# A change to a kernel

A Trainium2 kernel in Tile. Each change is traced through the code before it is run; then its result is given, and at the end why.

## The inputs

From the reference program:

~~~python
kernel_name = 'mk_recurrent_d1_jaxref_r4_57a778'
~~~

The reference program's inputs, by name, type and shape:

~~~text
L0_attn_x: float32 [16, 512, 256]
L0_attn_ln0_w: float32 [256]
L0_attn_ln0_b: float32 [256]
L0_attn_ln1_w: float32 [256]
L0_attn_ln1_b: float32 [256]
L0_attn_ln2_w: float32 [256]
L0_attn_ln2_b: float32 [256]
L0_attn_time_decay: float32 [256]
L0_attn_time_first: float32 [256]
L0_attn_tmk: float32 [256]
L0_attn_tmv: float32 [256]
L0_attn_tmr: float32 [256]
L0_attn_Wk: float32 [256, 256]
L0_attn_Wv: float32 [256, 256]
L0_attn_Wr: float32 [256, 256]
L0_attn_Wo: float32 [256, 256]
L0_attn_cmk: float32 [256]
L0_attn_cmr: float32 [256]
L0_attn_Wfk: float32 [1024, 256]
L0_attn_Wfr: float32 [256, 256]
L0_attn_Wfv: float32 [256, 1024]
L0_ffn_Wg: float32 [256, 8]
L0_ffn_W1: float32 [8, 256, 512]
L0_ffn_W2: float32 [8, 512, 256]
~~~

## The kernel

This version passes the check below.

~~~python
from contextlib import ExitStack
import concourse.bass as bass
import concourse.tile as tile
from concourse import mybir
from concourse.masks import make_identity
from concourse._compat import with_exitstack
F32 = mybir.dt.float32
I32 = mybir.dt.int32
AF = mybir.ActivationFunctionType
ALU = mybir.AluOpType
AX = mybir.AxisListType
PSUM = bass.MemoryType.PSUM
EPS = 1e-5
P = 128
VECS = ["ln1_w", "ln1_b", "ln2_w", "ln2_b", "time_decay", "time_first", "tmk", "tmv", "tmr", "cmk", "cmr"]
@with_exitstack
def rwkv_times_moe_kernel(ctx: ExitStack, tc: tile.TileContext, a, out: bass.AP):
    nc = tc.nc
    x = a["x"]
    B, T, C = x.shape
    E = a["Wg"].shape[1]
    F = a["W1"].shape[2]
    H = a["WfkT"].shape[1]
    NJ = T // P
    NC = C // P
    NF = F // P
    NH = H // P
    NT = B * NJ
    CAP = max(1, B * T // E)
    assert B * E == P and NC == 2 and NF == 4 and NH == 8 and T == 512
    const = ctx.enter_context(tc.tile_pool(name="const", bufs=1))
    work = ctx.enter_context(tc.tile_pool(name="work", bufs=1))
    pp_tr = ctx.enter_context(tc.tile_pool(name="pp_tr", bufs=2, space=PSUM))
    pp_mm = ctx.enter_context(tc.tile_pool(name="pp_mm", bufs=3, space=PSUM))
    pp_ot = ctx.enter_context(tc.tile_pool(name="pp_ot", bufs=2, space=PSUM))
    pp_sm = ctx.enter_context(tc.tile_pool(name="pp_sm", bufs=1, space=PSUM))
    ident = const.tile([P, P], F32, name="ident")
    make_identity(nc, ident)
    eps_t = const.tile([P, 1], F32, name="eps_t")
    nc.vector.memset(eps_t, EPS)
    lag = const.tile([P, P], I32, name="lag")
    nc.gpsimd.iota(lag, [[1, P]], base=0, channel_multiplier=-1)
    same = const.tile([P, P], F32, name="same")
    before = const.tile([P, P], F32, name="before")
    lagm = const.tile([P, P], I32, name="lagm")
    nc.vector.tensor_single_scalar(lagm, lag, E - 1, ALU.bitwise_and)
    nc.vector.tensor_scalar(same, lagm, 0.0, None, ALU.is_equal)
    nc.vector.tensor_scalar(before, lag, 0.0, None, ALU.is_gt)
    nc.vector.tensor_tensor(before, before, same, ALU.mult)
    order = const.tile([P, E], F32, name="order")
    for e in range(E):
        nc.vector.memset(order[:, e : e + 1], float(E - e))
    wg = const.tile([P, NC, E], F32, name="wg")
    nc.sync.dma_start(wg, a["Wg"].rearrange("(c p) e -> p c e", p=P))
    NV = len(VECS)
    rows = const.tile([NV * NC, P], F32, name="rows")
    for i, n in enumerate(VECS):
        nc.scalar.dma_start(rows[i * NC : (i + 1) * NC, :], a[n].rearrange("(c p) -> c p", p=P))
    ln0w = const.tile([P, C], F32, name="ln0w")
    ln0b = const.tile([P, C], F32, name="ln0b")
    nc.scalar.dma_start(ln0w, a["ln0_w"].partition_broadcast(P))
    nc.scalar.dma_start(ln0b, a["ln0_b"].partition_broadcast(P))
    cols = const.tile([P, NV * NC], F32, name="cols")
    ps_c = pp_sm.tile([P, NV * NC], F32, tag="sm", name="ps_c")
    nc.tensor.transpose(ps_c, rows, ident[: NV * NC, : NV * NC])
    nc.vector.tensor_copy(cols, ps_c)
    rest = const.tile([P, NV * NC], F32, name="rest")
    nc.vector.tensor_scalar(rest, cols, -1.0, 1.0, ALU.mult, ALU.add)
    i_td = VECS.index("time_decay") * NC
    wcol = const.tile([P, NC], F32, name="wcol")
    nc.scalar.activation(wcol, cols[:, i_td : i_td + NC], AF.Exp)
    nc.vector.tensor_scalar(wcol, wcol, -1.0, None, ALU.mult)
    def col(name, h, of=cols):
        i = VECS.index(name) * NC + h
        return of[:, i : i + 1]
    def weight(name, n_in, n_out):
        t = const.tile([P, n_in, n_out], F32, name=f"{name}_sb")
        nc.gpsimd.dma_start(t, a[name].rearrange("(c p) o -> p c o", p=P))
        return t
    wk = weight("WkT", NC, C)
    wv = weight("WvT", NC, C)
    wr = weight("WrT", NC, C)
    wo = weight("WoT", NC, C)
    wfk = weight("WfkT", NC, H)
    wfr = weight("WfrT", NC, C)
    wfv = weight("WfvT", NH, C)
    w1 = const.tile([P, E, NC, F], F32, name="w1_sb")
    w2 = const.tile([P, E, NF, C], F32, name="w2_sb")
    for e in range(E):
        nc.gpsimd.dma_start(w1[:, e], a["W1"][e].rearrange("(c p) f -> p c f", p=P))
        nc.gpsimd.dma_start(w2[:, e], a["W2"][e].rearrange("(c p) d -> p c d", p=P))
    mv_all = const.tile([P, NT, 2], F32, name="mv_all")
    rs_all = const.tile([P, NT], F32, name="rs_all")
    prob = const.tile([P, NT, E], F32, name="prob")
    gate = const.tile([P, NT, E], F32, name="gate")
    def load_x(b, name):
        t = work.tile([P, NJ, C], F32, tag="x", bufs=2, name=f"{name}{b}")
        nc.sync.dma_start(t, x[b].rearrange("(j p) c -> p j c", p=P))
        return t
    def ln_stats(src, mv, rs, name):
        st = work.tile([P, NJ, 6], F32, tag="st", bufs=2, name=f"st_{name}")
        for j in range(NJ):
            nc.vector.bn_stats(st[:, j, :], src[:, j, :])
        for j in range(NJ):
            nc.vector.bn_aggr(mv[:, j, :], st[:, j, :])
        sd = work.tile([P, NJ], F32, tag="sd", bufs=2, name=f"sd_{name}")
        nc.scalar.activation(sd, mv[:, :, 1], AF.Sqrt, bias=eps_t)
        nc.vector.reciprocal(rs, sd)
    def normalize(dst, src, mv, rs):
        for j in range(NJ):
            nc.vector.tensor_scalar(
                dst[:, j, :], src[:, j, :], mv[:, j, 0:1], rs[:, j : j + 1], ALU.subtract, ALU.mult
            )
    def transposed(src, h, name):
        ps = pp_tr.tile([P, T], F32, tag="tr", name=f"{name}_{h}")
        for j in range(NJ):
            nc.tensor.transpose(ps[:, j * P : (j + 1) * P], src[:, j, h * P : (h + 1) * P], ident)
        return ps
    def normalized_x(b, xt, name):
        g = slice(b * NJ, (b + 1) * NJ)
        xn = work.tile([P, NJ, C], F32, tag="tok", bufs=2, name=f"xn_{name}{b}")
        normalize(xn, xt, mv_all[:, g, :], rs_all[:, g])
        xnT = work.tile([P, NC, T], F32, tag="xnT", bufs=2, name=f"xnT_{name}{b}")
        for h in range(NC):
            ps = transposed(xn, h, f"xnps_{name}{b}")
            nc.any.tensor_copy(xnT[:, h, :], ps)
        return xn, xnT
    for b in range(B):
        g = slice(b * NJ, (b + 1) * NJ)
        xt = load_x(b, "xa")
        ln_stats(xt, mv_all[:, g, :], rs_all[:, g], f"a{b}")
        _, xnT = normalized_x(b, xt, "a")
        lg = pp_sm.tile([P, NJ, E], F32, tag="sm", name=f"lg{b}")
        for j in range(NJ):
            for h in range(NC):
                nc.tensor.matmul(
                    lg[:, j, :], lhsT=xnT[:, h, j * P : (j + 1) * P], rhs=wg[:, h, :],
                    start=(h == 0), stop=(h == NC - 1),
                )
        nc.vector.tensor_copy(prob.rearrange("p (j b) e -> p j b e", b=B)[:, :, b, :], lg)
    def over_e(t):
        return t[:, :, None].to_broadcast([P, NT, E])
    def route():
        buf = work.tile([P, 4, T], F32, tag="act", bufs=3, name="route_buf")
        red = work.tile([P, NT], F32, tag="red", name="red")
        nc.vector.tensor_reduce(red, prob, AX.X, ALU.max)
        nc.vector.tensor_tensor(prob, prob, over_e(red), ALU.subtract)
        nc.scalar.activation(prob, prob, AF.Exp)
        nc.vector.tensor_reduce(red, prob, AX.X, ALU.add)
        nc.vector.reciprocal(red, red)
        nc.vector.tensor_tensor(prob, prob, over_e(red), ALU.mult)
        pe = buf[:, 0, :]
        ps = pp_tr.tile([P, T], F32, tag="tr", name="ps_pe")
        for j in range(NJ):
            nc.tensor.transpose(ps[:, j * P : (j + 1) * P], prob[:, j * B : (j + 1) * B, :], ident)
        nc.vector.tensor_copy(pe, ps)
        junk = buf[:, 1, :]
        thr = const.tile([P, 1], I32, name="thr")
        nc.vector.memset(thr, 0)
        for bit in range(29, -1, -1):
            cand = work.tile([P, 1], I32, tag="cand", bufs=2, name=f"cand{bit}")
            cnt = work.tile([P, 1], F32, tag="cnt", bufs=2, name=f"cnt{bit}")
            enough = work.tile([P, 1], I32, tag="enough", bufs=2, name=f"enough{bit}")
            nc.vector.tensor_single_scalar(cand, thr, 1 << bit, ALU.bitwise_or)
            nc.vector.tensor_scalar(junk, pe, cand.bitcast(F32), None, ALU.is_ge, ALU.add, accum_out=cnt)
            total = pp_sm.tile([P, 1], F32, tag="sm", name=f"total{bit}")
            nc.tensor.matmul(total, lhsT=same, rhs=cnt, start=True, stop=True)
            nc.vector.tensor_scalar(enough, total, float(CAP), None, ALU.is_ge)
            nc.vector.copy_predicated(thr, enough, cand)
        thr_f = thr.bitcast(F32)
        gt = buf[:, 1, :]
        eq = buf[:, 2, :]
        n_gt = work.tile([P, 1], F32, tag="n_gt", name="n_gt")
        n_eq = work.tile([P, 1], F32, tag="n_eq", name="n_eq")
        nc.vector.tensor_scalar(gt, pe, thr_f, None, ALU.is_gt, ALU.add, accum_out=n_gt)
        nc.vector.tensor_scalar(eq, pe, thr_f, None, ALU.is_equal, ALU.add, accum_out=n_eq)
        room = work.tile([P, 1], F32, tag="room", name="room")
        tot = pp_sm.tile([P, 1], F32, tag="sm", name="tot_gt")
        nc.tensor.matmul(tot, lhsT=same, rhs=n_gt, start=True, stop=True)
        nc.vector.tensor_scalar(room, tot, -1.0, float(CAP), ALU.mult, ALU.add)
        prior = work.tile([P, 1], F32, tag="prior", name="prior")
        tot2 = pp_sm.tile([P, 1], F32, tag="sm", name="tot_eq")
        nc.tensor.matmul(tot2, lhsT=before, rhs=n_eq, start=True, stop=True)
        nc.vector.tensor_copy(prior, tot2)
        rank = buf[:, 3, :]
        nc.vector.tensor_tensor_scan(rank, eq, eq, prior, ALU.add, ALU.max)
        nc.vector.scalar_tensor_tensor(eq, rank, room, eq, ALU.is_le, ALU.mult)
        nc.vector.tensor_tensor(gt, gt, eq, ALU.add)
        sel = buf[:, 2, :].rearrange("p (t e) -> p t e", e=E)
        ps2 = pp_tr.tile([P, T], F32, tag="tr", name="ps_sel")
        for j in range(NJ):
            nc.tensor.transpose(ps2[:, j * P : (j + 1) * P], gt[:, j * P : (j + 1) * P], ident)
        nc.vector.tensor_copy(buf[:, 2, :], ps2)
        anys = work.tile([P, NT], F32, tag="red", name="anys")
        nc.vector.tensor_reduce(anys, sel, AX.X, ALU.max)
        nc.vector.tensor_scalar(anys, anys, -1.0, 1.0, ALU.mult, ALU.add)
        nc.vector.tensor_tensor(sel, sel, over_e(anys), ALU.max)
        score = buf[:, 3, :].rearrange("p (t e) -> p t e", e=E)
        nc.vector.tensor_tensor(score, prob, sel, ALU.mult)
        nc.vector.scalar_tensor_tensor(score, sel, -1.0, score, ALU.add, ALU.add)
        best = work.tile([P, NT], F32, tag="best", name="best")
        nc.vector.tensor_reduce(best, score, AX.X, ALU.max)
        nc.vector.tensor_tensor(sel, score, over_e(best), ALU.is_equal)
        nc.vector.tensor_tensor(sel, sel, order[:, None, :].to_broadcast([P, NT, E]), ALU.mult)
        first = work.tile([P, NT], F32, tag="red", name="first")
        nc.vector.tensor_reduce(first, sel, AX.X, ALU.max)
        nc.vector.tensor_tensor(sel, sel, over_e(first), ALU.is_equal)
        nc.vector.tensor_tensor(gate, sel, over_e(best), ALU.mult)
    def f4(name):
        return work.tile([P, NC, T], F32, tag="f4", bufs=6, name=name)
    def shifted_norm(src, mv, rs, wname, bname, name):
        n = work.tile([P, NJ, C], F32, tag="tok", bufs=2, name=f"n_{name}")
        normalize(n, src, mv, rs)
        hp = work.tile([P, NC, T + 1], F32, tag="hp", bufs=1, name=f"hp_{name}")
        nc.gpsimd.memset(hp[:, :, 0:1], 0.0)
        for h in range(NC):
            ps = transposed(n, h, f"nps_{name}")
            nc.scalar.activation(hp[:, h, 1:], ps, AF.Identity, bias=col(bname, h), scale=col(wname, h))
        return hp
    def mix(hp, tm, name):
        m = f4(f"mix_{name}")
        for h in range(NC):
            nc.scalar.mul(m[:, h, :], hp[:, h, 0:T], col(tm, h, rest))
            nc.vector.scalar_tensor_tensor(
                m[:, h, :], hp[:, h, 1:], col(tm, h), m[:, h, :], ALU.mult, ALU.add
            )
        return m
    def project(w, src, o, name):
        ps = pp_mm.tile([P, T], F32, tag="mm", name=name)
        for h in range(NC):
            nc.tensor.matmul(
                ps, lhsT=w[:, h, o * P : (o + 1) * P], rhs=src[:, h, :], start=(h == 0), stop=(h == NC - 1)
            )
        return ps
    def wkv(kT, vT, h, name):
        k, v = kT[:, h, :], vT[:, h, :]
        w, u = wcol[:, h : h + 1], col("time_first", h)
        def seq(tag, first):
            t = work.tile([P, T + 1], F32, tag=tag, name=f"{tag}_{name}")
            nc.gpsimd.memset(t[:, 0:1], first)
            return t
        pp, aa, bb = seq("pp", -1e38), seq("aa", 0.0), seq("bb", 0.0)
        pp0, aa0, bb0 = pp[:, 0:T], aa[:, 0:T], bb[:, 0:T]
        nc.vector.tensor_tensor_scan(pp[:, 1:], w.to_broadcast([P, T]), k, -1e38, ALU.add, ALU.max)
        ee = work.tile([P, 2, T], F32, tag="ee", bufs=2, name=f"ee_{name}")
        nc.vector.scalar_tensor_tensor(ee[:, 0, :], pp0, w, pp[:, 1:], ALU.add, ALU.subtract)
        nc.vector.tensor_tensor(ee[:, 1, :], k, pp[:, 1:], ALU.subtract)
        nc.scalar.activation(ee, ee, AF.Exp)
        ff = work.tile([P, 2, T], F32, tag="ee", bufs=2, name=f"ff_{name}")
        nc.vector.scalar_tensor_tensor(ff[:, 1, :], k, u, pp0, ALU.add, ALU.max)
        nc.vector.tensor_tensor(ff[:, 0, :], pp0, ff[:, 1, :], ALU.subtract)
        nc.vector.scalar_tensor_tensor(ff[:, 1, :], k, u, ff[:, 1, :], ALU.add, ALU.subtract)
        nc.scalar.activation(ff, ff, AF.Exp)
        ev = pp0
        nc.gpsimd.tensor_tensor(ev, ee[:, 1, :], v, ALU.mult)
        nc.vector.tensor_tensor_scan(bb[:, 1:], ee[:, 0, :], ee[:, 1, :], 0.0, ALU.mult, ALU.add)
        nc.vector.tensor_tensor_scan(aa[:, 1:], ee[:, 0, :], ev, 0.0, ALU.mult, ALU.add)
        nc.gpsimd.tensor_tensor(v, ff[:, 1, :], v, ALU.mult)
        nc.vector.tensor_tensor(bb0, ff[:, 0, :], bb0, ALU.mult)
        nc.vector.tensor_tensor(bb0, bb0, ff[:, 1, :], ALU.add)
        nc.vector.tensor_tensor(aa0, ff[:, 0, :], aa0, ALU.mult)
        nc.vector.tensor_tensor(v, v, aa0, ALU.add)
        nc.vector.reciprocal(bb0, bb0)
        nc.vector.tensor_tensor(v, v, bb0, ALU.mult)
    def token_major(lhsT_of, w, n, j, ps, jj):
        for c in range(n):
            nc.tensor.matmul(
                ps[:, jj, :], lhsT=lhsT_of(c, j), rhs=w[:, c, :], start=(c == 0), stop=(c == n - 1)
            )
    def recurrent(b):
        xt = load_x(b, "xc")
        xn, xnT = normalized_x(b, xt, "c")
        mv = work.tile([P, 3, NJ, 2], F32, tag="mv", bufs=2, name=f"mv{b}")
        rs = work.tile([P, 3, NJ], F32, tag="rs", bufs=2, name=f"rs{b}")
        ln_stats(xn, mv[:, 0], rs[:, 0], f"c{b}_0")
        x0 = work.tile([P, NJ, C], F32, tag="x0", bufs=2, name=f"x0_{b}")
        normalize(x0, xn, mv[:, 0], rs[:, 0])
        nc.gpsimd.tensor_tensor(x0, x0, ln0w[:, None, :].to_broadcast([P, NJ, C]), ALU.mult)
        nc.gpsimd.tensor_tensor(x0, x0, ln0b[:, None, :].to_broadcast([P, NJ, C]), ALU.add)
        ln_stats(x0, mv[:, 1], rs[:, 1], f"c{b}_1")
        hp = shifted_norm(x0, mv[:, 1], rs[:, 1], "ln1_w", "ln1_b", f"1_{b}")
        xk = mix(hp, "tmk", f"k{b}")
        kT = f4(f"kT{b}")
        for o in range(NC):
            nc.scalar.copy(kT[:, o, :], project(wk, xk, o, f"k_{b}_{o}"))
        xv = mix(hp, "tmv", f"v{b}")
        vT = f4(f"vT{b}")
        for o in range(NC):
            nc.vector.tensor_copy(vT[:, o, :], project(wv, xv, o, f"v_{b}_{o}"))
        xr = mix(hp, "tmr", f"r{b}")
        srT = f4(f"srT{b}")
        for o in range(NC):
            nc.scalar.activation(srT[:, o, :], project(wr, xr, o, f"r_{b}_{o}"), AF.Sigmoid)
        for h in range(NC):
            wkv(kT, vT, h, f"{b}_{h}")
        nc.gpsimd.tensor_tensor(vT, vT, srT, ALU.mult)
        for j0 in range(0, NJ, 2):
            ps = pp_ot.tile([P, 2, C], F32, tag="ot", name=f"o_{b}_{j0}")
            for jj in range(2):
                token_major(lambda c, j: vT[:, c, j * P : (j + 1) * P], wo, NC, j0 + jj, ps, jj)
            nc.vector.tensor_tensor(x0[:, j0 : j0 + 2, :], x0[:, j0 : j0 + 2, :], ps, ALU.add)
        ln_stats(x0, mv[:, 2], rs[:, 2], f"c{b}_2")
        hp2 = shifted_norm(x0, mv[:, 2], rs[:, 2], "ln2_w", "ln2_b", f"2_{b}")
        xk2 = mix(hp2, "cmk", f"k2{b}")
        xr2 = mix(hp2, "cmr", f"r2{b}")
        kf = []
        for q in range(NH // 4):
            t = work.tile([P, 4, T], F32, tag="act", bufs=3, name=f"kf{b}_{q}")
            for o in range(4):
                nc.scalar.activation(t[:, o, :], project(wfk, xk2, q * 4 + o, f"f_{b}_{q}_{o}"), AF.Relu)
            nc.gpsimd.tensor_tensor(t, t, t, ALU.mult)
            kf.append(t)
        for j0 in range(0, NJ, 2):
            psr = pp_ot.tile([P, 2, C], F32, tag="ot", name=f"fr_{b}_{j0}")
            for jj in range(2):
                token_major(lambda c, j: xr2[:, c, j * P : (j + 1) * P], wfr, NC, j0 + jj, psr, jj)
            fr = work.tile([P, 2, C], F32, tag="fr", bufs=2, name=f"frs_{b}_{j0}")
            nc.scalar.activation(fr, psr, AF.Sigmoid)
            psv = pp_ot.tile([P, 2, C], F32, tag="ot", name=f"kv_{b}_{j0}")
            for jj in range(2):
                token_major(lambda c, j: kf[c // 4][:, c % 4, j * P : (j + 1) * P], wfv, NH, j0 + jj, psv, jj)
            nc.vector.tensor_tensor(fr, fr, psv, ALU.mult)
            nc.vector.tensor_tensor(x0[:, j0 : j0 + 2, :], x0[:, j0 : j0 + 2, :], fr, ALU.add)
        return xt, xnT, x0
    def experts(b, xt, xnT, s):
        acc = work.tile([P, NJ, C], F32, tag="acc", bufs=1, name=f"acc{b}")
        for e in range(E):
            act = work.tile([P, NF, T], F32, tag="act", bufs=3, name=f"act{b}_{e}")
            for f in range(NF):
                nc.scalar.activation(act[:, f, :], project(w1[:, e], xnT, f, f"h_{b}_{e}_{f}"), AF.Gelu)
            for j0 in range(0, NJ, 2):
                ps = pp_ot.tile([P, 2, C], F32, tag="ot", name=f"y_{b}_{e}_{j0}")
                for jj in range(2):
                    token_major(lambda c, j: act[:, c, j * P : (j + 1) * P], w2[:, e], NF, j0 + jj, ps, jj)
                for jj in range(2):
                    j = j0 + jj
                    gt = gate[:, j * B + b, e : e + 1]
                    if e == 0:
                        nc.vector.tensor_scalar(acc[:, j, :], ps[:, jj, :], gt, None, ALU.mult)
                    else:
                        nc.vector.scalar_tensor_tensor(
                            acc[:, j, :], ps[:, jj, :], gt, acc[:, j, :], ALU.mult, ALU.add
                        )
        nc.scalar.activation(acc, acc, AF.Silu)
        nc.gpsimd.tensor_tensor(s, s, acc, ALU.mult)
        nc.gpsimd.tensor_tensor(s, s, xt, ALU.add)
        nc.sync.dma_start(out[b].rearrange("(j p) c -> p j c", p=P), s)
    route()
    ready = recurrent(0)
    for b in range(B):
        nxt = recurrent(b + 1) if b + 1 < B else None
        experts(b, *ready)
        ready = nxt
_OUTS = [((16, 512, 256), "float32")]
_TRANSPOSED = ["Wk", "Wv", "Wr", "Wo", "Wfk", "Wfr", "Wfv"]
_PLAIN = ["x", "ln0_w", "ln0_b"] + VECS
def kernel(**inputs):
    import numpy as _np
    import concourse.bacc as _bacc
    import concourse.tile as _tile
    from concourse import mybir as _mybir
    from concourse.bass_utils import run_bass_kernel_spmd as _run
    given = {n: _np.asarray(inputs[f"L0_attn_{n}"]) for n in _PLAIN}
    given |= {f"{n}T": _np.asarray(inputs[f"L0_attn_{n}"]).T for n in _TRANSPOSED}
    given |= {n: _np.asarray(inputs[f"L0_ffn_{n}"]) for n in ("Wg", "W1", "W2")}
    nc = _bacc.Bacc("TRN2", target_bir_lowering=False, num_devices=1)
    arrays, args = {}, {}
    for name, v in given.items():
        v = _np.ascontiguousarray(v)
        arrays[f"in_{name}_dram"] = v
        args[name] = nc.dram_tensor(f"in_{name}_dram", v.shape, _mybir.dt.from_np(v.dtype), kind="ExternalInput").ap()
    outs = []
    for i, (shape, dtype) in enumerate(_OUTS):
        dt = _mybir.dt.from_np(_np.dtype(dtype))
        outs.append(nc.dram_tensor(f"out_{i}_dram", shape, dt, kind="ExternalOutput").ap())
    with _tile.TileContext(nc) as tc:
        rwkv_times_moe_kernel(tc, args, outs[0])
    r = _run(nc, [arrays], core_ids=[0])
    return r.results[0]["out_0_dram"]
~~~

## The check

Each version is built for the chip and then run in the instruction-level simulator with its race detector on. The run must end, and the outputs must be finite and agree with the reference within bounds. A version can fail by a data race, a semaphore race, a deadlock, NaN or inf, wrong values, a read of memory that it has not written, or a refusal by the build. The simulator fills memory that was never written with NaN and refuses most reads of bytes that still belong to an earlier tile. Tile gives a tile its slot at its first write; tiles of one tag take their slots in the order in which the code first writes them, while other ready work may be reordered; a deadlock over slots is found when the kernel is built.

## Change 1, to the kernel above

~~~diff
--- before.py
+++ after.py
@@ -125,7 +125,7 @@
             ps = transposed(xn, h, f"xnps_{name}{b}")
             nc.any.tensor_copy(xnT[:, h, :], ps)
         return xn, xnT
-    for b in range(B):
+    def logits(b):
         g = slice(b * NJ, (b + 1) * NJ)
         xt = load_x(b, "xa")
         ln_stats(xt, mv_all[:, g, :], rs_all[:, g], f"a{b}")
@@ -141,6 +141,9 @@
     def over_e(t):
         return t[:, :, None].to_broadcast([P, NT, E])
     def route():
+        for b in range(B):
+            logits(b)
+            yield
         buf = work.tile([P, 4, T], F32, tag="act", bufs=3, name="route_buf")
         red = work.tile([P, NT], F32, tag="red", name="red")
         nc.vector.tensor_reduce(red, prob, AX.X, ALU.max)
@@ -167,6 +170,8 @@
             nc.tensor.matmul(total, lhsT=same, rhs=cnt, start=True, stop=True)
             nc.vector.tensor_scalar(enough, total, float(CAP), None, ALU.is_ge)
             nc.vector.copy_predicated(thr, enough, cand)
+            if bit % 4 == 0:
+                yield
         thr_f = thr.bitcast(F32)
         gt = buf[:, 1, :]
         eq = buf[:, 2, :]
@@ -267,7 +272,7 @@
             nc.tensor.matmul(
                 ps[:, jj, :], lhsT=lhsT_of(c, j), rhs=w[:, c, :], start=(c == 0), stop=(c == n - 1)
             )
-    def recurrent(b):
+    def recurrent(b, done):
         xt = load_x(b, "xc")
         xn, xnT = normalized_x(b, xt, "c")
         mv = work.tile([P, 3, NJ, 2], F32, tag="mv", bufs=2, name=f"mv{b}")
@@ -279,6 +284,7 @@
         nc.gpsimd.tensor_tensor(x0, x0, ln0b[:, None, :].to_broadcast([P, NJ, C]), ALU.add)
         ln_stats(x0, mv[:, 1], rs[:, 1], f"c{b}_1")
         hp = shifted_norm(x0, mv[:, 1], rs[:, 1], "ln1_w", "ln1_b", f"1_{b}")
+        yield
         xk = mix(hp, "tmk", f"k{b}")
         kT = f4(f"kT{b}")
         for o in range(NC):
@@ -291,8 +297,10 @@
         srT = f4(f"srT{b}")
         for o in range(NC):
             nc.scalar.activation(srT[:, o, :], project(wr, xr, o, f"r_{b}_{o}"), AF.Sigmoid)
+        yield
         for h in range(NC):
             wkv(kT, vT, h, f"{b}_{h}")
+            yield
         nc.gpsimd.tensor_tensor(vT, vT, srT, ALU.mult)
         for j0 in range(0, NJ, 2):
             ps = pp_ot.tile([P, 2, C], F32, tag="ot", name=f"o_{b}_{j0}")
@@ -301,6 +309,7 @@
             nc.vector.tensor_tensor(x0[:, j0 : j0 + 2, :], x0[:, j0 : j0 + 2, :], ps, ALU.add)
         ln_stats(x0, mv[:, 2], rs[:, 2], f"c{b}_2")
         hp2 = shifted_norm(x0, mv[:, 2], rs[:, 2], "ln2_w", "ln2_b", f"2_{b}")
+        yield
         xk2 = mix(hp2, "cmk", f"k2{b}")
         xr2 = mix(hp2, "cmr", f"r2{b}")
         kf = []
@@ -310,6 +319,7 @@
                 nc.scalar.activation(t[:, o, :], project(wfk, xk2, q * 4 + o, f"f_{b}_{q}_{o}"), AF.Relu)
             nc.gpsimd.tensor_tensor(t, t, t, ALU.mult)
             kf.append(t)
+        yield
         for j0 in range(0, NJ, 2):
             psr = pp_ot.tile([P, 2, C], F32, tag="ot", name=f"fr_{b}_{j0}")
             for jj in range(2):
@@ -321,7 +331,7 @@
                 token_major(lambda c, j: kf[c // 4][:, c % 4, j * P : (j + 1) * P], wfv, NH, j0 + jj, psv, jj)
             nc.vector.tensor_tensor(fr, fr, psv, ALU.mult)
             nc.vector.tensor_tensor(x0[:, j0 : j0 + 2, :], x0[:, j0 : j0 + 2, :], fr, ALU.add)
-        return xt, xnT, x0
+        done[b] = xt, xnT, x0
     def experts(b, xt, xnT, s):
         acc = work.tile([P, NJ, C], F32, tag="acc", bufs=1, name=f"acc{b}")
         for e in range(E):
@@ -341,16 +351,24 @@
                         nc.vector.scalar_tensor_tensor(
                             acc[:, j, :], ps[:, jj, :], gt, acc[:, j, :], ALU.mult, ALU.add
                         )
+            yield
         nc.scalar.activation(acc, acc, AF.Silu)
         nc.gpsimd.tensor_tensor(s, s, acc, ALU.mult)
         nc.gpsimd.tensor_tensor(s, s, xt, ALU.add)
         nc.sync.dma_start(out[b].rearrange("(j p) c -> p j c", p=P), s)
-    route()
-    ready = recurrent(0)
+    def together(main, other):
+        for _ in main:
+            next(other, None)
+        for _ in other:
+            pass
+    def in_turn(*gens):
+        for g in gens:
+            yield from g
+    done = {}
+    together(route(), in_turn(recurrent(0, done), recurrent(1, done)))
     for b in range(B):
-        nxt = recurrent(b + 1) if b + 1 < B else None
-        experts(b, *ready)
-        ready = nxt
+        other = recurrent(b + 1, done) if 1 <= b < B - 1 else iter(())
+        together(experts(b, *done.pop(b)), other)
 _OUTS = [((16, 512, 256), "float32")]
 _TRANSPOSED = ["Wk", "Wv", "Wr", "Wo", "Wfk", "Wfr", "Wfv"]
 _PLAIN = ["x", "ln0_w", "ln0_b"] + VECS
~~~

### Trace

**Step 1. The hunks in order.**
- `for b in range(B):` becomes `def logits(b)`. Its body is unchanged: `xa{b}` in tag `x`, `xnT_a{b}` in tag `xnT`, `xn_a{b}` in tag `tok`, `lg` in PSUM tag `sm`, and a slice of `prob`.
- `route()` now runs the 16 `logits(b)` calls with a `yield` after each. It also yields inside the bit loop when `bit % 4 == 0`.
- `recurrent(b, done)` becomes a generator with six yields, and its result goes to `done[b]` instead of a return value.
- `experts` yields after each expert.
- `together` and `in_turn` are new drivers. The tail runs `route()` beside `recurrent(0)` then `recurrent(1)`, and later `experts(b)` beside `recurrent(b + 1)` for b from 1 to 14.
- No pool, tag, `bufs` count or shape changes.

**Step 2. Constants.** `_OUTS` gives out as (16, 512, 256), so B = 16, T = 512, C = 256. From `assert B * E == P`, E = 8. NJ = 4, NC = 2, NT = 64.

**Step 3. Python order.** `in_turn(recurrent(0, done), recurrent(1, done))` is advanced by `next(other, None)` once per yield of `route()`. The yields of `recurrent` are: after `hp` (1), after `srT` (2), after `wkv` h=0 (3), after `wkv` h=1 (4), after `hp2` (5), after `kf` (6). The seventh `next` finishes `recurrent(0)`, sets `done[0]`, and, since `yield from` falls through to the next generator, runs `recurrent(1)` to its first yield in the same call. The thirteenth `next` finishes `recurrent(1)`.

`route()` yields 16 times in logits and then at bits 28, 24, 20, 16, 12, 8, 4, 0, which is 24 times in all. Both recurrent passes are therefore traced entirely between logits calls: `recurrent(1)` begins right after `logits(6)` and ends right after `logits(12)`.

**Step 4. Are the names and the results in order?** `done` is filled for 0 and 1 before `experts(0)`. `experts(1)` runs beside `recurrent(2)`, and `together` drains `other`, so `done[2]` exists for the next trip. The last is `recurrent(15)` at b = 14, and b = 15 gets an empty iterator. `done.pop(b)` always finds its key.

**Step 5. Tag `x`, two slots.** The line is `work.tile([P, NJ, C], F32, tag="x", bufs=2, ...)`, first written by its `nc.sync.dma_start`. The first writes now come in this order in the code:

- `xa0` (logits 0), `xc0` (recurrent 0, next #1),
- `xa1`, `xa2`, `xa3`, `xa4`, `xa5`, `xa6` (logits 1 to 6),
- `xc1` (recurrent 1, in next #7),
- `xa7` (logits 7), and so on to `xa15`.

How long does each live? An `xa{b}` is read by `ln_stats` and by `normalize` in `normalized_x`, and then is free. An `xc{b}` goes into `done[b]` as `xt`, and its last reader is `nc.gpsimd.tensor_tensor(s, s, xt, ALU.add)` at the end of `experts(b)`.

First trips: `xa0` takes one slot and `xc0` the other. `xa1` takes the slot of `xa0` once that is free. If slots come from a free pool, `xa2` to `xa6` each use that same slot in turn, because `xc0` holds the other throughout. If slots rotated strictly, `xa2` would already need the slot of `xc0`.

Middle trip: `xc1` takes the slot left by `xa6`. Both slots are now held by `xc0` and `xc1`. `xa7` needs one of them.

**Step 6. Can `xc0` or `xc1` be released before `xa7` is written?** The release of `xc0` waits for its read in `experts(0)`. That read is on `s` after `nc.gpsimd.tensor_tensor(s, s, acc, ALU.mult)`, so it depends on `acc`. `acc` is written with `gt = gate[:, j * B + b, e : e + 1]` as its scalar. `gate` is written by the last line of `route()`, `nc.vector.tensor_tensor(gate, sel, over_e(best), ALU.mult)`.

That chain goes back to `nc.vector.tensor_reduce(red, prob, AX.X, ALU.max)` over all of `prob`. `prob` includes the slice `[:, :, 7, :]`, written by `logits(7)` from `lg7`. `lg7` comes from `xnT_a7`, that from `xn_a7`, and that from `xa7`.

The cycle is: `xa7` waits for a slot; the slot waits for `experts(0)` or `experts(1)`; both wait for `gate`; `gate` waits for `logits(7)`, which waits for `xa7`.

**Step 7. Could a reordering escape it?** First writes within one tag keep code order, so `xa7` cannot be written before `xc1`, nor `xa8` to `xa15`. Other ready work may move, but nothing in it releases `xc0` or `xc1`: their only late reader is the `xt` add, which is behind `gate`. `xc1` is read early by `normalized_x`, yet its last reader is still in `experts(1)`. No free slot appears on any schedule.

**Step 8. Tag `xnT`, also two slots.** `xnT_c0` and `xnT_c1` are read in `experts` by `project(w1[:, e], xnT, f, ...)`. Does this hold the slot in the same way? Those projections and the Gelu do not read `gate`. But the eight experts share `act` with `bufs=3` and `ps` from `pp_ot` with two slots, and `ps` is released only after the gate multiply into `acc`. So `xnT_c0` is not fully read before `gate` either. `xnT_a7` meets the same wall as `xa7`.

**Step 9. The other tags.**
- `act`: `kf0_*` and `kf1_*` are read within their own recurrent pass, `route_buf` comes after them, and three slots would serve.
- `x0`, two slots: `x0_0` and `x0_1` fill both, and `x0_2` comes after `experts(0)` in the code.
- `hp`, one slot, is used only by recurrent passes, which run one after another.
- `tok`: each `xn_c` and `n_` tile dies inside a segment.
- PSUM `sm`: the recurrent pass does not use it, so `lg` and `total` are still successive.
- `f4`: six tiles before `wkv`, then `mix_k2` and `mix_r2` take freed slots.

No new operand type appears anywhere: every instruction is an old one moved, so engine and memory rules are untouched.

**Step 10. Weighing.** The slot cycle on `x` (and again on `xnT`) is certain on every schedule. It is met while slots are allocated, before the simulator starts, so no race or value fault can come ahead of it. No space sum changes and the Python order is sound, so no earlier refusal is seen. The forecast is a deadlock over slots at build, with `xa7` waiting behind `xc0` and `xc1`.

Verdict before the run: it deadlocks (chance of passing: 3 in 100).

### Result

The version deadlocked.

~~~text
DeadlockException: Deadlock detected!
Tile xa7_835 (needed by I-836, InstDMACopy from kernel.py::98) is waiting for a slot of tag 'x' of pool 'work' (bufs=2); all of that tag's slots are held by xc0_203, xc1_763.
Tile hp_1_2_2185 (needed by I-2186, InstMemset from kernel.py::220) is waiting for a slot of tag 'hp' of pool 'work' (bufs=1); all of that tag's slots are held by hp_2_1_1127.
Tile pp_2_1_2384 (needed by I-2385, InstMemset from kernel.py::245) is waiting for a slot of tag 'pp' of pool 'work' (bufs=1); all of that tag's slots are held by pp_2_0_2319.
Tile aa_2_1_2386 (needed by I-2387, InstMemset from kernel.py::245) is waiting for a slot of tag 'aa' of pool 'work' (bufs=1); all of that tag's slots are held by aa_2_0_2321.
Tile bb_2_1_2388 (needed by I-2389, InstMemset from kernel.py::245) is waiting for a slot of tag 'bb' of pool 'work' (bufs=1); all of that tag's slots are held by bb_2_0_2323.
If the tiles on a line above must be live at the same time, raise bufs= for their tag or give some of them another tag.
  line 394, in kernel: with _tile.TileContext(nc) as tc:
~~~

## Trying a fix

Steps 5 and 6 found this fault: `xa7_835` is the tile of `logits(7)`, and `xc0_203` and `xc1_763` hold both slots of tag `x` (`bufs=2`) until the experts read `gate`. The `yield` after `logits(b)` starts those passes too early, so it must go.

~~~diff
--- before.py
+++ after.py
@@ -144,5 +144,4 @@
         for b in range(B):
             logits(b)
-            yield
         buf = work.tile([P, 4, T], F32, tag="act", bufs=3, name="route_buf")
         red = work.tile([P, NT], F32, tag="red", name="red")
~~~

All sixteen `xa` and `xnT_a` tiles now precede `xc0`, so the routing chain needs neither held slot. The `hp`, `pp`, `aa` and `bb` waits should go with it. Both passes still mix with the bit loop: eight yields, then `together` drains the rest. In `act`, `route_buf`, `kf0_0` and `kf0_1` fill exactly three slots, and `kf0_*` need no gate for release. No space total changes. The remaining risk is a hidden ordering fault from the new interleaving, which seems small. Chance of passing: 91 in 100.

The patched version passed the check.

The run confirms that no slot deadlock is left and that the outputs agree; the patched version was not run on a chip. The patch cures the fault. It gives up the mixing of `logits` with the recurrent passes, a part of the change. The bit loop yields eight times and both passes need thirteen `next` calls, so the rest of `recurrent(1)` is drained after `route()`; more yields in that loop would mix more of `recurrent(1)` with it, but would not bring back the mixing with `logits`. The sentence that the `yield` must go is too strict: the cycle is broken as long as `xc0` and `xc1`, and likewise `xnT_c0` and `xnT_c1`, are not both placed before the last `logits` tile of their tag.

## Why change 1 failed

The deciding rule comes from the check's text: tiles of one tag are first written in code order. Tiles that must outlive `route()` therefore cannot hold every slot of a tag while `route()` still has tiles of that tag to write. Before the change the `logits` loop stood ahead of `route()` and `recurrent(0)`, so every `xa` tile was first written before `xc0`.

The `hp`, `pp`, `aa` and `bb` lines are likely knock-on: `hp_2_1` is filled from `n_2_1` through tag `tr`, and both the `tok` and the `tr` tiles it needs come in the code after those of `logits(7)`.

On a chip. The build stops while the instructions are being ordered, so no program exists and nothing reaches a chip.

The trace in hindsight. Step 6 decided it and holds, as does step 3, which put `recurrent(1)` right after `logits(6)`. The counts hold: 16 + 8 = 24 yields of `route()`, six yields per `recurrent`, the thirteenth `next` finishing the second. The message shows that `xa2` to `xa6` did find a slot, the point step 5 left open between a free pool and strict rotation. Step 8's second cycle on `xnT` is not named in the message; the patched version, tracing all `logits` first, removes it as well. The trace did not foresee the stalls on `hp`, `pp`, `aa` and `bb`.

To carry over. When generators interleave phases that share a tag, list that tag's first writes in the new code order and find each tile's last reader: if long-lived tiles can fill every slot before a tile that their last reader depends on, the build deadlocks.
